# A change to a kernel

A Trainium2 kernel in raw Bass. Each change is traced through the code before it is run; then its result is given, and at the end why.

## The inputs

From the reference program:

~~~python
kernel_name = 'mk_gnn_resnorm_d1_gnn_r8_e929a3'
~~~

The reference program's inputs, by name, type and shape:

~~~text
x: float32 [12500, 64]
src: int32 [412500]
dst: int32 [412500]
edge_attr_18: float32 [412500, 18]
L0_gnn_qkv_w: float32 [64, 128]
L0_gnn_qkv_b: float32 [128]
L0_gnn_k_rpe_w: float32 [18, 32]
L0_gnn_k_rpe_b: float32 [32]
L0_gnn_q_rpe_w: float32 [18, 32]
L0_gnn_q_rpe_b: float32 [32]
L0_gnn_v_rpe_w: float32 [18, 64]
L0_gnn_v_rpe_b: float32 [64]
~~~

## The kernel

This version passes the check below. Parts that the changes do not touch are left out, as marked.

~~~python
import math
from contextlib import ExitStack
import numpy as np
import concourse.bass as bass
from concourse import mybir
F32 = mybir.dt.float32
BF16 = mybir.dt.bfloat16
I16 = mybir.dt.int16
I32 = mybir.dt.int32
ALU = mybir.AluOpType
ACT = mybir.ActivationFunctionType
AX = mybir.AxisListType
P = 128
N, E = 12500, 412500
DIM, H, D = 64, 4, 8
DH, VD = H * D, DIM // H
ATTR = 18
NB = math.ceil(N / P)
NN = NB * P
CT = 4
CE = CT * P
NU = 4
NCH = math.ceil(E / (CE * NU)) * NU
EP = NCH * CE
NT = NCH * CT
KV = DH + DIM
REC = KV + H
WP = 101
WG = NCH // WP
WIN = 96
K_ROWS = WIN + ATTR + 1
FEAT = KV + DH
BIG = 1.0e30
S0 = 56
SP = 16
SUM = 4
RB = 4
GN = 14
SX = 16
RROWS = EP + S0 + SX
XG = 7
assert WP * WG == NCH and NCH % NU == 0 and NB % (2 * XG) == 0 and NT % 32 == 0
def row_of(v):
    return v.rearrange("(a n) -> a n", a=1)
def gnn_kernel(nc, x, xT, src_lin, src_tiles, dst_lin, dst_tiles, attr, qkv_w, qkv_b, k_rpe_w, k_rpe_b,
               q_rpe_w, q_rpe_b, v_rpe_w, v_rpe_b, out):
    lo_dram = nc.dram_tensor("lo_dram", (NCH, CE), BF16, kind="Internal").ap()
    src_dram = nc.dram_tensor("src_dram", (NCH, CE), I16, kind="Internal").ap()
    dl_dram = nc.dram_tensor("dl_dram", (NCH, CE), BF16, kind="Internal").ap()
    win_dram = nc.dram_tensor("win_dram", (NCH,), I32, kind="Internal").ap()
    over_dram = nc.dram_tensor("over_dram", (NCH,), F32, kind="Internal").ap()
    kv_dram = nc.dram_tensor("kv_dram", (NN, KV), F32, kind="Internal").ap()
    rec_dram = nc.dram_tensor("rec_dram", (RROWS, REC), F32, kind="Internal").ap()
    with ExitStack() as keep:
        def kept(name, shape, dt=F32):
            return keep.enter_context(nc.sbuf_tensor(name, shape, dt))
        T = dict(
            iota_row=kept("iota_row", [P, P], BF16),
            iota_f=kept("iota_f", [P, P]),
            iota_p=kept("iota_p", [P, 1]),
            ident=kept("ident", [P, P]),
            later=kept("later", [P, P]),
            q_tab=kept("q_tab", [P, NB, DH]),
            earlier=kept("earlier", [P, P], BF16),
            base=kept("base", [P, NB]),
            deg=kept("deg", [P, NB]),
            w_attr=kept("w_attr", [P, FEAT]),
            win_row=kept("win_row", [1, NCH], I32),
            flag=kept("flag", [1, 1], I32),
        )
        digits = keep.enter_context(ExitStack())
        T["lo_f"] = digits.enter_context(nc.sbuf_tensor("lo_f", [P, NT], F32))
        T["hi_f"] = digits.enter_context(nc.sbuf_tensor("hi_f", [P, NT], F32))
        T["src_f"] = digits.enter_context(nc.sbuf_tensor("src_f", [P, NT], F32))
# ... lines 75 to 79 left out
        attend_stage(nc, T, x, rec_dram, out)
def tables_stage(nc, T, xT, src_lin, src_tiles, dst_lin, qkv_w, qkv_b, k_rpe_w, k_rpe_b,
                 q_rpe_w, q_rpe_b, v_rpe_w, v_rpe_b, lo_dram, src_dram, dl_dram, win_dram, over_dram, kv_dram,
                 rec_dram):
    iota_row, iota_f, iota_p, ident, later = (T[k] for k in ("iota_row", "iota_f", "iota_p", "ident", "later"))
    lo_f, hi_f, src_f, q_tab = (T[k] for k in ("lo_f", "hi_f", "src_f", "q_tab"))
    base, deg, w_attr, earlier = (T[k] for k in ("base", "deg", "w_attr", "earlier"))
    win_row, flag = T["win_row"], T["flag"]
    GT, PAIRS, NG = 16, 8, 2
    SIGNS = 6
    HPAIRS = (GT - SIGNS) // 2
    GROUPS = NT // GT
    NXG = NB // XG
    with ExitStack() as ctx:
        def sb(name, shape, dt=F32):
            return ctx.enter_context(nc.sbuf_tensor(name, shape, dt))
        def sem(name):
            return ctx.enter_context(nc.semaphore(name))
# ... lines 98 to 127 left out
        ps_hist = ctx.enter_context(nc.psum_tensor("ps_hist", [P, 512], F32))
        ps_sign = ctx.enter_context(nc.psum_tensor("ps_sign", [P, 512], F32))
        ps_half = ctx.enter_context(nc.psum_tensor("ps_half", [P, 512], F32))
        ps_row = ctx.enter_context(nc.psum_tensor("ps_row", [P, 512], F32))
        ps_x = [ctx.enter_context(nc.psum_tensor(f"ps_x{i}", [P, 8, P], F32)) for i in range(2)]
        src_in, srcl_in, dst_in = sem("src_in"), sem("srcl_in"), sem("dst_in")
        w_zero, w_in, wq_in, x_ones = sem("w_zero"), sem("w_in"), sem("wq_in"), sem("x_ones")
        iotas, consts, diag = sem("iotas"), sem("consts"), sem("diag")
# ... lines 136 to 151 left out
        def _(sp):
            sp.dma_start(src_i[:, :], src_tiles).then_inc(src_in, 16)
            sp.dma_start(w_qkv[0:DIM, :], qkv_w).then_inc(wq_in, 16)
            sp.dma_start(w_qkv[DIM:DIM + 1, :], row_of(qkv_b)).then_inc(wq_in, 16)
            sp.wait_ge(x_ones, 2)
            for i in range(2):
                sp.dma_start(xt[i][0:DIM, :], xT[:, i * XG * P:(i + 1) * XG * P]).then_inc(x_in[i], 16)
            sp.dma_start(dst_l[:, :, :], dst_lin.rearrange("(p g e) -> p g e", p=WP, g=WG)).then_inc(dst_in, 16)
            sp.dma_start(srcl_i[:, :], src_lin.rearrange("(p t) -> p t", p=P)).then_inc(srcl_in, 16)
            sp.wait_ge(w_zero, 1)
            for c, w, b in ((0, k_rpe_w, k_rpe_b), (DH, v_rpe_w, v_rpe_b), (KV, q_rpe_w, q_rpe_b)):
                n = w.shape[1]
                sp.dma_start(w_attr[WIN:WIN + ATTR, c:c + n], w).then_inc(w_in, 16)
                sp.dma_start(w_attr[K_ROWS - 1:K_ROWS, c:c + n], row_of(b)).then_inc(w_in, 16)
            sp.wait_ge(win_made, 2)
            sp.dma_start(win_dram.rearrange("(p g) -> p g", p=WP), win_i[:, :]).then_inc(win_out, 16)
            sp.dma_start(over_dram.rearrange("(p g) -> p g", p=WP), over[:, :]).then_inc(win_out, 16)
            sp.wait_ge(loc_made, WG)
            sp.dma_start(dl_dram.rearrange("(p g) e -> p g e", p=WP), dst_loc[:, :, :]).then_inc(loc_out, 16)
            sp.wait_ge(win_out, 32)
            sp.dma_start(win_row[:, :], row_of(win_dram)).then_inc(win_in, 16)
            sp.dma_start(over_row[:, :], row_of(over_dram)).then_inc(win_in, 16)
            sp.wait_ge(lo_made, 2)
            sp.dma_start(lo_dram.rearrange("c e -> (c e)").rearrange("(p t) -> p t", p=P), lo_lin[:, :]).then_inc(lo_out, 16)
            sp.dma_start(src_dram.rearrange("c e -> (c e)").rearrange("(p t) -> p t", p=P), src_lin16[:, :]).then_inc(lo_out, 16)
            sp.wait_ge(tail_zero, 1)
            sp.dma_start(rec_dram[EP:RROWS, :], tail[:, :]).then_inc(tail_out, 16)
            def table_out(g, i):
                sp.wait_ge(kv_made, g + 1)
                sp.dma_start(kv_dram[bass.ds(g * XG * P, XG * P), :].rearrange("(b p) f -> p b f", p=P),
                             kvt[i][:, :, :]).then_inc(kv_out[i], 16)
            with sp.Fori(0, NXG // 2 - 1) as it:
                for i in range(2):
                    sp.wait_ge(x_done, 2 * it + i + 1)
                    sp.dma_start(xt[i][0:DIM, :], xT[:, bass.ds((2 * it + 2 + i) * XG * P, XG * P)]).then_inc(x_in[i], 16)
                    table_out(2 * it + i, i)
            for i in range(2):
                table_out(NXG - 2 + i, i)
            for i in range(2):
                sp.wait_ge(kv_out[i], 16 + 16 * (NXG // 2))
            sp.wait_ge(tail_out, 16)
            sp.wait_ge(lo_out, 32)
            sp.wait_ge(loc_out, 16)
            sp.wait_ge(win_in, 32)
            sp.wait_ge(w_in, 16 * n_w)
        @block.gpsimd
        def _(pool):
            pool.iota(iota_i[:, :], pattern=[[1, P]], base=0, channel_multiplier=0).then_inc(iotas, 1)
            pool.iota(iota_pi[:, :], pattern=[[0, 1]], base=0, channel_multiplier=1).then_inc(iotas, 1)
            pool.memset(ident[:, :], 0.0).then_inc(diag, 1)
            pool.memset(later[:, :], 1.0).then_inc(diag, 1)
            pool.memset(earlier[:, :], 1.0).then_inc(diag, 1)
            pool.wait_ge(diag, 3)
            pool.affine_select(out=ident[:, :], in_=ident[:, :], compare_op=ALU.not_equal, fill=1.0,
                               base=0, pattern=[[-1, P]], channel_multiplier=1).then_inc(diag, 1)
            pool.affine_select(out=later[:, :], in_=later[:, :], compare_op=ALU.is_gt, fill=0.0,
                               base=0, pattern=[[1, P]], channel_multiplier=-1).then_inc(diag, 1)
            pool.affine_select(out=earlier[:, :], in_=earlier[:, :], compare_op=ALU.is_gt, fill=0.0,
                               base=0, pattern=[[-1, P]], channel_multiplier=1).then_inc(diag, 1)
            pool.memset(tail[:, :], 0.0).then_inc(tail_zero, 1)
            pool.wait_ge(diag, 6)
        @block.vector
        def _(dve):
            n = 0
            def step(ins):
                nonlocal n
                n += 1
                ins.then_inc(steps, 1)
                dve.wait_ge(steps, n)
            dve.memset(xt[0][DIM:DIM + 1, :], 1.0).then_inc(x_ones, 1)
            dve.memset(xt[1][DIM:DIM + 1, :], 1.0).then_inc(x_ones, 1)
            dve.memset(w_attr[:, :], 0.0).then_inc(w_zero, 1)
            dve.memset(zeros[:, :], 0.0).then_inc(consts, 1)
            dve.memset(ones[:, :], 1.0).then_inc(consts, 1)
            dve.wait_ge(iotas, 2)
            dve.tensor_copy(iota_row[:, :], iota_i[:, :]).then_inc(consts, 1)
            dve.tensor_copy(iota_f[:, :], iota_i[:, :]).then_inc(consts, 1)
            dve.tensor_copy(iota_p[:, :], iota_pi[:, :]).then_inc(consts, 1)
            dve.wait_ge(consts, 5)
            dve.tensor_single_scalar(cols_half[:, :], iota_f[:, 0:NB + 1], -0.5, ALU.add).then_inc(half_made, 1)
# ... lines 232 to 238 left out
            dve.wait_ge(narrowed, 2)
            dve.tensor_copy(src_f[:, :], src_i[:, :]).then_inc(narrowed, 1)
            def one_hots(g, i):
                def tiles(t, pairs, n):
                    return t[:, bass.ds(GT * g, 2 * pairs)].rearrange("p (k a t) -> p k a t", a=1, t=2).broadcast_to((P, pairs, n, 2))
# ... lines 244 to 246 left out
                dve.tensor_tensor(h_hi[i][:, :, :, :], value[:, 0:NB, :].unsqueeze(1).broadcast_to((P, HPAIRS, NB, 2)), tiles(hi_w, HPAIRS, NB),
                                  ALU.is_equal).then_inc(one_rows, 1)
            FIRST = 4
            for g in range(FIRST):
# ... lines 251 to 290 left out
        def _(pe):
            pe.sem_inc(tallied, NG)
            pe.wait_ge(consts, 5)
            for ps in (ps_hist, ps_sign):
                nc.tensor.matmul(ps[:, 0:NB + 1], zeros[:, :], zeros[:, 0:NB + 1], start=True, stop=False,
                                 skip_group_check=True)
            def tally(g, i):
                pe.wait_ge(one_rows, g + 1)
                for k in range(GT - SIGNS):
                    nc.tensor.matmul(ps_hist[:, 0:NB], h_lo[i][:, k // 2, :, k % 2], h_hi[i][:, k // 2, :, k % 2],
                                     start=False, stop=False, skip_group_check=True)
                pe.wait_ge(hi_signs, g + 1)
                for k in range(GT - SIGNS, GT):
                    last = nc.tensor.matmul(ps_sign[:, 0:NB + 1], h_lo[i][:, k // 2, :, k % 2], s_hi[i][:, k - (GT - SIGNS), :],
                                            start=False, stop=False, skip_group_check=True)
                last.then_inc(tallied, 1)
            pe.wait_ge(wq_in, 32)
            with pe.Fori(0, NXG // 2) as it:
                for i in range(2):
                    for b in range(XG):
                        tally(2 * XG * it + XG * i + b, (XG * i + b) % NG)
                        if b == 0:
                            pe.wait_ge(x_in[i], 16 * it + 16)
                            pe.wait_ge(q_read, 2 * it + i + 1)
                        last = nc.tensor.matmul(ps_x[i][:, b, :], xt[i][:, b * P:(b + 1) * P], w_qkv[:, :],
                                                start=True, stop=True)
                    last.then_inc(x_done, 1)
            with pe.Fori(NB // NG, GROUPS // NG) as it:
                for i in range(NG):
                    tally(NG * it + i, i)
            pe.wait_ge(sums_made, 1)
            pe.wait_ge(diag, 6)
            nc.tensor.matmul(ps_row[:, 0:1], later[:, :], incl[:, NB - 1:NB], start=True,
                             stop=True).then_inc(rows_summed, 1)
        @block.scalar
        def _(act):
            act.sem_inc(q_read, 2)
            for i in range(2):
                act.sem_inc(kv_out[i], 16)
            act.wait_ge(narrowed, 2)
            act.activation(lo_f[:, :], lo_w[:, :], ACT.Copy).then_inc(widened, 1)
            act.activation(hi_f[:, :], hi_w[:, :], ACT.Copy).then_inc(widened, 1)
            act.wait_ge(half_made, 1)
            act.activation(ps_half[:, 0:NB + 1], cols_half[:, :], ACT.Copy).then_inc(half_copied, 1)
            act.wait_ge(half_copied, 1)
            act.wait_ge(widened, 2)
            def higher(g, i):
                act.wait_ge(tallied, g + 1)
                for k in range(SIGNS):
                    last = act.activation(s_hi[i][:, k, :], ps_half[:, 0:NB + 1], ACT.Sign, scale=-1.0,
                                          bias=hi_f[:, bass.ds(GT * g + GT - SIGNS + k, 1)])
                last.then_inc(hi_signs, 1)
            def tables(xg, i, turn):
                act.wait_ge(x_done, xg + 1)
                act.wait_ge(kv_out[i], 16 * turn + 16)
                act.activation(kvt[i][:, :, :], ps_x[i][:, 0:XG, DH:DH + KV], ACT.Copy).then_inc(kv_made, 1)
                act.activation(q_tab[:, bass.ds(xg * XG, XG), :], ps_x[i][:, 0:XG, 0:DH], ACT.Copy,
                               scale=float(D) ** -0.5).then_inc(q_read, 1)
            def groups_of(xg, i, turn, before):
                for b in range(XG):
                    higher(XG * xg + b, (XG * i + b) % NG)
                    if b == 1 and before:
                        tables(xg - 1, (i - 1) % 2, turn + (i - 1) // 2)
            groups_of(0, 0, 0, False)
            with act.Fori(0, NXG // 2 - 1) as it:
                groups_of(2 * it + 1, 1, it, True)
                groups_of(2 * it + 2, 0, it + 1, True)
            groups_of(NXG - 1, 1, NXG // 2 - 1, True)
            with act.Fori(NB // NG, NB // NG + 1) as it:
                for i in range(NG):
                    higher(NG * it + i, i)
            tables(NXG - 1, 1, NXG // 2 - 1)
            with act.Fori(NB // NG + 1, GROUPS // NG) as it:
                for i in range(NG):
                    higher(NG * it + i, i)
def sort_stage(nc, T, attr, dst_tiles, lo_dram, src_dram, dl_dram, kv_dram, rec_dram):
    iota_row, iota_p, ident, earlier = (T[k] for k in ("iota_row", "iota_p", "ident", "earlier"))
    lo_f, hi_f, src_f, base, w_attr, win_row, flag = (T[k] for k in ("lo_f", "hi_f", "src_f", "base", "w_attr", "win_row", "flag"))
    with ExitStack() as ctx:
        def sb(name, shape, dt=F32):
            return ctx.enter_context(nc.sbuf_tensor(name, shape, dt))
        def sem(name):
            return ctx.enter_context(nc.semaphore(name))
        dst_i = sb("dst_i", [P, NT], I32)
        lo_b = [sb(f"lo_b{c}", [P, CE], BF16) for c in range(NU)]
        src_b = [sb(f"src_b{c}", [P, CE], I16) for c in range(NU)]
        dst_b = [sb(f"dst_b{c}", [WIN, CE], BF16) for c in range(NU)]
        edge_in = [sb(f"edge_in{c}", [P, CE]) for c in range(NU)]
        w_in = [sb(f"w_in{c}", [P, FEAT]) for c in range(NU)]
        kvg = [sb(f"kvg{c}", [P, CT, KV]) for c in range(NU)]
        dst_x = [sb(f"dst_x{c}", [P, CT], I32) for c in range(NU)]
        lo_hotT = [sb(f"lo_hotT{c}", [P, CE]) for c in range(NU)]
        lo_hot = [sb(f"lo_hot{c}", [P, CT, P], BF16) for c in range(NU)]
        hi_hot = [sb(f"hi_hot{c}", [P, CT, NB], BF16) for c in range(NU)]
        free_rec = [sb(f"free_rec{i}", [P, NB]) for i in range(2)]
        picked = [sb(f"picked{c}", [P, CT, NB]) for c in range(NU)]
        matches = [sb(f"matches{c}", [P, CT, P], BF16) for c in range(NU)]
        rank = [sb(f"rank{c}", [P, CT]) for c in range(NU)]
        first = [sb(f"first{c}", [P, CT]) for c in range(NU)]
        place_i = [sb(f"place_i{c}", [P, CT], I32) for c in range(NU)]
        recs = [sb(f"recs{c}", [P, CT, REC]) for c in range(NU)]
        qk = [sb(f"qk{i}", [P, CT, DH]) for i in range(2)]
        def pb(name, shape):
            return ctx.enter_context(nc.psum_tensor(name, shape, F32))
        ps_const = pb("ps_const", [P, 4, P])
        ps_cnt = pb("ps_cnt", [P, 512])
        ps_feat = [pb(f"ps_feat{c}", [P, CT, FEAT]) for c in range(NU)]
        ps_look = [pb(f"ps_look{i}", [P, CT, P]) for i in range(2)]
        slots_set, dst_in = sem("slots_set"), sem("sort_dst_in")
        loaded = [sem(f"loaded{c}") for c in range(NU)]
        lo_hotT_made, dst_hotT_made, hots_made, ranked = sem("lo_hotT_made"), sem("dst_hotT_made"), sem("hots_made"), sem("ranked")
        kv_got = [sem(f"kv_got{c}") for c in range(NU)]
        gathers = sem("kv_gathers")
        feats, kv_copied, dotted, filled = sem("feats"), sem("kv_copied"), sem("dotted"), sem("filled")
        counted, table_ready, looked, placed = sem("counted"), sem("table_ready"), sem("looked"), sem("placed")
        scattered = [sem(f"scattered{c}") for c in range(NU)]
        units_sent = sem("units_sent")
        LOADS = {False: 16 * 5, True: 16 * 3}
        def steps(eng, step):
            for u in range(NU):
                step(u, u, 0)
            with eng.Fori(1, NCH // NU - 1) as it:
                for j in range(NU):
                    step(NU * it + j, j, it)
            for u in range(NCH - NU, NCH):
                step(u, u % NU, u // NU)
        def starts(u, n):
            return isinstance(u, int) and u < n
        def ends(u, n):
            return isinstance(u, int) and u >= NCH - n
        def slot(j, turn, back):
            return (j - back) % NU, turn + (j - back) // NU
        def load_loop(sp, general):
            if general:
                sp.dma_start(dst_i[:, :], dst_tiles).then_inc(dst_in, 16)
            def step(u, j, turn):
                if not starts(u, NU):
                    sp.wait_ge(ranked, u - NU + 1)
                    sp.wait_ge(feats, u - NU + 1)
                at_u = bass.ds(u, 1)
                sp.dma_start(edge_in[j][WIN:WIN + ATTR, :].rearrange("a (j e) -> a j e", j=CT),
                             attr[at_u, :, :].rearrange("u (j a) e -> a (u j) e", j=CT)).then_inc(loaded[j], 16)
                sp.dma_start(lo_b[j][:, :], spread(lo_dram, u, P)).then_inc(loaded[j], 16)
                sp.dma_start(src_b[j][:, :], spread(src_dram, u, P)).then_inc(loaded[j], 16)
                if not general:
                    sp.dma_start(dst_b[j][:, :], spread(dl_dram, u, WIN)).then_inc(loaded[j], 16)
                    w = sp.value_load(win_row[0:1, at_u], min_val=0, max_val=NN - WIN)
                    sp.dma_start(w_in[j][0:WIN, 0:KV], kv_dram[bass.ds(w, WIN), :]).then_inc(loaded[j], 16)
            steps(sp, step)
        def send_loop(pool, general):
            def gather(u, j, turn):
                pool.wait_ge(dst_hotT_made, u + 1)
                pool.sem_inc(gathers, 1)
                for m in range(CT):
                    pool.indirect_dma_start(kvg[j][:, m, :], None, kv_dram,
                                            bass.IndirectOffsetOnAxis(dst_x[j][:, m:m + 1], 0)).then_inc(kv_got[j], 16)
            def send(u, j):
                pool.wait_ge(filled, 2 * u + 2)
                pool.sem_inc(units_sent, 1)
                for m in range(CT):
                    pool.indirect_dma_start(rec_dram[:, :], bass.IndirectOffsetOnAxis(place_i[j][:, m:m + 1], 0),
                                            recs[j][:, m, :], None).then_inc(scattered[j], 16)
            def step(u, j, turn):
                if general:
                    gather(u, j, turn)
                if not starts(u, 2):
                    send(u - 2, slot(j, turn, 2)[0])
            steps(pool, step)
            for u in range(NCH - 2, NCH):
                send(u, u % NU)
            for j in range(NU):
                pool.wait_ge(scattered[j], 16 * CT * (NCH // NU))
        def vector_loop(dve, general):
            def turned(u, j, turn):
                dve.wait_ge(loaded[j], LOADS[general] * turn + LOADS[general])
                dve.tensor_scalar(lo_hotT[j][:, :], lo_b[j][:, :], iota_p[:, 0:1], None, ALU.is_equal).then_inc(lo_hotT_made, 1)
            def at_dst(u, j):
                if general:
                    dve.tensor_copy(dst_x[j][:, :], dst_i[:, bass.ds(u * CT, CT)]).then_inc(dst_hotT_made, 1)
                else:
                    dve.tensor_scalar(edge_in[j][0:WIN, :], dst_b[j][:, :], iota_p[0:WIN, 0:1], None,
                                      ALU.is_equal).then_inc(dst_hotT_made, 1)
            def hots(u, j):
                tiles = bass.ds(u * CT, CT)
                dve.tensor_tensor(lo_hot[j][:, :, :], lo_f[:, tiles].unsqueeze(2).broadcast_to((P, CT, P)),
                                  ps_const[:, 0:1, :].broadcast_to((P, CT, P)), ALU.is_equal)
                dve.tensor_tensor(hi_hot[j][:, :, :], hi_f[:, tiles].unsqueeze(2).broadcast_to((P, CT, NB)),
                                  ps_const[:, 0:1, 0:NB].broadcast_to((P, CT, NB)), ALU.is_equal).then_inc(hots_made, 1)
            def ranks(u, j):
                for m in range(CT):
                    last = dve.scalar_tensor_tensor(
                        matches[j][:, m, :], src_b[j][:, P * m:P * (m + 1)], src_f[:, bass.ds(u * CT + m, 1)], ps_const[:, 1, :],
                        ALU.is_equal, ALU.mult, accum_out=rank[j][:, m:m + 1])
                last.then_inc(ranked, 1)
            def pick(u, j, m):
                if m == 0:
                    dve.wait_ge(looked, u + 1)
                ins = dve.tensor_tensor_reduce(
                    out=picked[j][:, m, :], in0=hi_hot[j][:, m, :], in1=ps_look[j % 2][:, m, 0:NB], scale=1.0, scalar=0.0,
                    op0=ALU.mult, op1=ALU.add, accum_out=first[j][:, m:m + 1])
                if m == CT - 1:
                    ins.then_inc(placed, 1)
            def dots(u, j):
                dve.wait_ge(kv_copied, u + 1)
                dve.wait_ge(placed, u + 1)
                dve.wait_ge(ranked, u + 1)
                dve.tensor_tensor(place_i[j][:, :], first[j][:, :], rank[j][:, :], ALU.add).then_inc(filled, 1)
                dve.tensor_tensor(qk[j % 2][:, :, :], ps_feat[j][:, :, KV:FEAT], recs[j][:, :, 0:DH], ALU.mult).then_inc(dotted, 1)
                dve.wait_ge(dotted, u + 1)
                dve.tensor_reduce(recs[j][:, :, KV:REC], qk[j % 2][:, :, :].rearrange("p j (h d) -> p j h d", h=H),
                                  AX.X, ALU.add).then_inc(filled, 1)
            def step(u, j, turn):
                ahead, ahead_turn = slot(j, turn, -1)
                behind, _ = slot(j, turn, 1)
                before, _ = slot(j, turn, 2)
                if not ends(u, 1):
                    turned(u + 1, ahead, ahead_turn)
                if not starts(u, 1):
                    pick(u - 1, behind, 0)
                    pick(u - 1, behind, 1)
                if not ends(u, 1):
                    at_dst(u + 1, ahead)
                if not starts(u, 1):
                    pick(u - 1, behind, 2)
                    pick(u - 1, behind, 3)
                if not ends(u, 1):
                    hots(u + 1, ahead)
                    ranks(u + 1, ahead)
                if not starts(u, 2):
                    dots(u - 2, before)
            if general:
                dve.wait_ge(dst_in, 16)
            turned(0, 0, 0)
            at_dst(0, 0)
            hots(0, 0)
            ranks(0, 0)
            steps(dve, step)
            for m in range(CT):
                pick(NCH - 1, (NCH - 1) % NU, m)
            for u in range(NCH - 2, NCH):
                dots(u, u % NU)
        def tensor_loop(pe, general):
            def step(u, j, turn):
                for m in range(CT):
                    t = CT * u + m
                    if m == 0:
                        pe.wait_ge(hots_made, u + 1)
                    pe.wait_ge(table_ready, t + 1)
                    nc.tensor.matmul(ps_cnt[:, 0:NB], lo_hot[j][:, m, :], hi_hot[j][:, m, :], start=False, stop=False,
                                     skip_group_check=True).then_inc(counted, 1)
                    if m == 0:
                        pe.wait_ge(lo_hotT_made, u + 1)
                        if not starts(u, 2):
                            pe.wait_ge(placed, u - 1)
                    last = nc.tensor.matmul(ps_look[j % 2][:, m, 0:NB], lo_hotT[j][:, P * m:P * (m + 1)], free_rec[m % 2][:, :],
                                            start=True, stop=True)
                    if m == CT - 1:
                        last.then_inc(looked, 1)
                    if m == 0:
                        pe.wait_ge(loaded[j], LOADS[general] * turn + LOADS[general])
                        if general:
                            pe.wait_ge(kv_got[j], 16 * CT * turn + 16 * CT)
                        else:
                            pe.wait_ge(dst_hotT_made, u + 1)
                        if not starts(u, NU):
                            pe.wait_ge(dotted, u - NU + 1)
                    tile = slice(P * m, P * (m + 1))
                    if general:
                        nc.tensor.matmul(ps_feat[j][:, m, :], edge_in[j][WIN:K_ROWS, tile], w_in[j][WIN:K_ROWS, :],
                                         start=True, stop=False)
                        last = nc.tensor.matmul(ps_feat[j][:, m, 0:KV], ident[:, :], kvg[j][:, m, :], start=False, stop=True)
                    else:
                        last = nc.tensor.matmul(ps_feat[j][:, m, :], edge_in[j][0:K_ROWS, tile], w_in[j][0:K_ROWS, :],
                                                start=True, stop=True)
                    if m == CT - 1:
                        last.then_inc(feats, 1)
            steps(pe, step)
        def scalar_loop(act, general):
            def records(u, j, turn):
                act.wait_ge(feats, u + 1)
                if not starts(u, NU):
                    act.wait_ge(scattered[j], 16 * CT * turn)
                act.activation(recs[j][:, :, 0:KV], ps_feat[j][:, :, 0:KV], ACT.Copy).then_inc(kv_copied, 1)
            def step(u, j, turn):
                for m in range(CT):
                    act.wait_ge(counted, CT * u + m + 1)
                    act.activation(free_rec[(m + 1) % 2][:, :], ps_cnt[:, 0:NB], ACT.Copy).then_inc(table_ready, 1)
                    if m == 0 and not starts(u, 1):
                        before, before_turn = slot(j, turn, 1)
                        records(u - 1, before, before_turn)
            steps(act, step)
            records(NCH - 1, (NCH - 1) % NU, NCH // NU - 1)
        def both_ways(eng, loop):
            general = eng.value_load(flag[0:1, 0:1], min_val=0, max_val=1)
            with eng.If(general < 1):
                loop(eng, False)
            with eng.Else():
                loop(eng, True)
        block = ctx.enter_context(nc.Block())
        @block.sync
        def _(sp):
            sp.wait_ge(slots_set, 2 * NU)
            both_ways(sp, load_loop)
        @block.gpsimd
        def _(pool):
            both_ways(pool, send_loop)
        @block.vector
        def _(dve):
            for c in range(NU):
                dve.memset(edge_in[c][WIN:P, :], 1.0).then_inc(slots_set, 1)
                dve.tensor_copy(w_in[c][:, :], w_attr[:, :]).then_inc(slots_set, 1)
            dve.tensor_copy(ps_const[:, 0, :], iota_row[:, :]).then_inc(slots_set, 1)
            dve.tensor_copy(ps_const[:, 1, :], earlier[:, :]).then_inc(slots_set, 1)
            dve.wait_ge(slots_set, 2 * NU + 2)
            both_ways(dve, vector_loop)
        @block.tensor
        def _(pe):
            nc.tensor.matmul(ps_cnt[:, 0:NB], ident[:, :], base[:, :], start=True, stop=False, skip_group_check=True)
            both_ways(pe, tensor_loop)
        @block.scalar
        def _(act):
            act.activation(free_rec[0][:, :], base[:, :], ACT.Copy).then_inc(table_ready, 1)
            both_ways(act, scalar_loop)
def spread(table, chunk, rows):
    return table[bass.ds(chunk, 1), :].partition_broadcast(rows).rearrange("p a e -> p (a e)")
def attend_stage(nc, T, x, rec_dram, out):
    iota_f, ident, q_tab, base, deg = (T[k] for k in ("iota_f", "ident", "q_tab", "base", "deg"))
    with ExitStack() as ctx:
        def sb(name, shape, dt=F32):
            return ctx.enter_context(nc.sbuf_tensor(name, shape, dt))
        def sem(name):
            return ctx.enter_context(nc.semaphore(name))
        def pb(name, shape):
            return ctx.enter_context(nc.psum_tensor(name, shape, F32))
        more_dram = nc.dram_tensor("more_dram", (NB,), I32, kind="Internal").ap()
# ... lines 626 to 661 left out
        ends, eps_set, rooted, normed, y_out = sem("ends"), sem("eps_set"), sem("rooted"), sem("normed"), sem("y_out")
# ... lines 663 to 671 left out
        MORE = 16
        def steps(eng, step):
            for b in range(2):
                step(b, b, 0)
            with eng.Fori(0, (NB - 2 - RB) // RB) as it:
                for j in range(RB):
                    step(RB * it + 2 + j, 2 + j, it)
            for b in range(NB - RB, NB):
                step(b, b % RB, b // RB)
        def is_last(b, n):
            return isinstance(b, int) and b >= NB - n
        def is_first(b, n):
            return isinstance(b, int) and b < n
        def by_head(t):
            return t.rearrange("p (h d) -> p h d", h=H)
        def further(eng, b, passes, one):
            m = eng.value_load(more[0:1, bass.ds(b, 1)], min_val=0, max_val=EP)
            with eng.If(m > 0):
# ... lines 690 to 698 left out
        def _(sp):
            sp.dma_start(y[:, :, :], x.rearrange("(b p) f -> p b f", p=P)).then_inc(x_in, 16)
            sp.wait_ge(more_made, 1)
            sp.dma_start(more_dram.rearrange("(b a) -> b a", a=1), more_i[:, :]).then_inc(more_out, 16)
            sp.wait_ge(more_out, 16)
            sp.dma_start(more[:, :], row_of(more_dram)).then_inc(more_in, 16)
            full = N // P
            for g in range(NB // GN):
                sp.wait_ge(normed, g + 1)
                b0, b1 = g * GN, min((g + 1) * GN, full)
                sp.dma_start(out[b0 * P:b1 * P, :].rearrange("(b p) f -> p b f", p=P), y[:, b0:b1, :]).then_inc(y_out, 16)
            sp.dma_start(out[full * P:N, :], y[0:N - full * P, full, :]).then_inc(y_out, 16)
            sp.wait_ge(y_out, 16 * (NB // GN + 1))
        @block.gpsimd
        def _(pool):
            def gather(r, b):
                pool.tensor_copy(idx[r][:, :], start_i[:, bass.ds(b, 1)]).then_inc(idx_made, 1)
                pool.wait_ge(idx_made, b + 1)
                pool.sem_inc(gathers, 1)
                pool.indirect_dma_start(rec[r][:, :, :].rearrange("p s f -> p (s f)"), None, rec_dram[:, :],
                                        bass.IndirectOffsetOnAxis(idx[r][:, 0:1], 0)).then_inc(rec_in[r], 16)
            def edge_part(r, b, turn):
                i = r % 2
                if not is_first(b, 2):
                    pool.wait_ge(with_known, b - 1)
                pool.tensor_tensor(beyond[i][:, :], iota_f[:, 0:S0], deg[:, bass.ds(b, 1)].broadcast_to((P, S0)),
                                   ALU.subtract).then_inc(beyond_made, 1)
                pool.wait_ge(beyond_made, b + 1)
                pool.sem_inc(masks, 1)
                pool.tensor_scalar(past[i][:, :], beyond[i][:, :], 0.0, -BIG, ALU.is_ge, ALU.mult).then_inc(past_made, 1)
                pool.wait_ge(rec_in[r], 16 * turn + 16)
                pool.wait_ge(past_made, b + 1)
                pool.tensor_tensor(known[i][:, :, :].rearrange("p h s -> p s h"), rec[r][:, :, KV:REC],
                                   past[i][:, :].unsqueeze(2).broadcast_to((P, S0, H)), ALU.add).then_inc(known_made, 1)
            def add_on(b, j):
                r, i = j % RB, j % 2
                row = y[:, bass.ds(b, 1), :].rearrange("p a f -> p (a f)")
                pool.wait_ge(whole, b + 1)
                pool.wait_ge(den_inv, b + 1)
                pool.tensor_tensor(by_head(acc[i][:, :]), by_head(acc[i][:, :]),
                                   den[r][:, :].unsqueeze(2).broadcast_to((P, H, VD)), ALU.mult).then_inc(scaled, 1)
                pool.wait_ge(scaled, b + 1)
                pool.tensor_tensor(row, acc[i][:, :], row, ALU.add).then_inc(added, 1)
            def step(b, j, turn):
                r = j % RB
                if not is_first(b, 2):
                    further(pool, b - 2, passes, gather_more)
                    add_on(b - 2, j - 2)
                if not is_last(b, 2):
                    edge_part((j + 2) % RB, b + 2, turn + (j + 2) // RB)
                if not is_last(b, RB):
                    pool.wait_ge(dve_spent, b + 1)
                    gather(r, b + RB)
            def gather_more(done):
                pool.wait_ge(xi_made, done + 1)
                pool.sem_inc(gathers, 1)
                pool.indirect_dma_start(rec_x[:, :, :].rearrange("p s f -> p (s f)"), None, rec_dram[:, :],
                                        bass.IndirectOffsetOnAxis(idx_x[:, 0:1], 0)).then_inc(xr_in, 16)
            pool.sem_inc(added, 2)
            pool.wait_ge(start_made, 1)
            for b in range(RB):
                gather(b, b)
            edge_part(0, 0, 0)
            edge_part(1, 1, 0)
            pool.wait_ge(x_in, 16)
            pool.wait_ge(more_in, 16)
            passes = count(pool, "pool_passes")
            steps(pool, step)
            for b in range(NB - 2, NB):
                further(pool, b, passes, gather_more)
                add_on(b, b)
        @block.tensor
        def _(pe):
            nc.tensor.transpose(ps_deg, deg[:, :], ident[:, :]).then_inc(deg_up, 1)
            def step(b, j, turn):
                i = j % 2
                pe.wait_ge(dve_spent, b + 1)
                for k in range(0, S0, SUM):
                    last = nc.tensor.matmul(ps_sum[i][:, 0:SUM, :], ident[:, :], msg[i][:, k:k + SUM, :], start=(k == 0),
                                            stop=(k + SUM == S0))
                last.then_inc(summed, 1)
            steps(pe, step)
# ... lines 781 to 867 left out
            def step(b, j, turn):
                r, i = j % RB, j % 2
                nothing = lambda: None
                dot, total, edge, top = (nothing,) * 4 if is_last(b, 1) else logit_ops(b + 1, j + 1, turn + (j + 1) // RB)
                gather_sums, more_and_safe, invert = (nothing,) * 3 if is_first(b, 2) else sum_ops(b - 2, j - 2)
                gather_sums()
                dot()
                more_and_safe()
                dve.wait_ge(expd, b + 1)
                products_of_values(dve, rec[r], ps_prob[i][:, :, 0:S0], msg[i], 0, S0 // 2)
                total()
                invert()
                products_of_values(dve, rec[r], ps_prob[i][:, :, 0:S0], msg[i], S0 // 2, S0).then_inc(dve_spent, 1)
                edge()
                top()
# ... lines 883 to 914 left out
            def softmax(b, j):
                act.wait_ge(topped, b + 1)
                exps(ps_prob[j % 2][:, :, 0:S0], ps_lg[j % 2][:, :, 0:S0], neg[j % RB], den[j % RB], expd)
# ... lines 918 to 921 left out
            def step(b, j, turn):
                if not is_last(b, 2):
                    query(b + 2, j + 2)
                if not is_first(b, 2):
                    further(act, b - 2, passes, one_more)
                if not is_last(b, 1):
                    softmax(b + 1, j + 1)
                if not is_first(b, 2):
                    statistics(b - 2)
# ... lines 931 to 955 left out
def kernel(x, src, dst, edge_attr_18, L0_gnn_qkv_w, L0_gnn_qkv_b, L0_gnn_k_rpe_w, L0_gnn_k_rpe_b,
# ... lines 957 to 978 left out
    for name, a in arrays.items():
        a = np.ascontiguousarray(a)
        feed[f"in_{name}"] = a
        args.append(nc.dram_tensor(f"in_{name}", a.shape, mybir.dt.from_np(a.dtype), kind="ExternalInput").ap())
    args.append(nc.dram_tensor("out_y", (N, DIM), F32, kind="ExternalOutput").ap())
# ... lines 984 to 987 left out
~~~

## The check

Each version is built for the chip and then run in the instruction-level simulator with its race detector on. The run must end, and the outputs must be finite and agree with the reference within bounds. A version can fail by a data race, a semaphore race, a deadlock, NaN or inf, wrong values, a read of memory that it has not written, or a refusal by the build. The simulator fills memory that was never written with NaN and refuses most reads of bytes that still belong to an earlier tile.

## Change 1, to the kernel above

~~~diff
--- before.py
+++ after.py
@@ -61,7 +61,6 @@
             ident=kept("ident", [P, P]),
             later=kept("later", [P, P]),
             q_tab=kept("q_tab", [P, NB, DH]),
-            earlier=kept("earlier", [P, P], BF16),
             base=kept("base", [P, NB]),
             deg=kept("deg", [P, NB]),
             w_attr=kept("w_attr", [P, FEAT]),
@@ -83,7 +82,7 @@
                  rec_dram):
     iota_row, iota_f, iota_p, ident, later = (T[k] for k in ("iota_row", "iota_f", "iota_p", "ident", "later"))
     lo_f, hi_f, src_f, q_tab = (T[k] for k in ("lo_f", "hi_f", "src_f", "q_tab"))
-    base, deg, w_attr, earlier = (T[k] for k in ("base", "deg", "w_attr", "earlier"))
+    base, deg, w_attr = (T[k] for k in ("base", "deg", "w_attr"))
     win_row, flag = T["win_row"], T["flag"]
     GT, PAIRS, NG = 16, 8, 2
     SIGNS = 6
@@ -200,16 +199,13 @@
             pool.iota(iota_pi[:, :], pattern=[[0, 1]], base=0, channel_multiplier=1).then_inc(iotas, 1)
             pool.memset(ident[:, :], 0.0).then_inc(diag, 1)
             pool.memset(later[:, :], 1.0).then_inc(diag, 1)
-            pool.memset(earlier[:, :], 1.0).then_inc(diag, 1)
-            pool.wait_ge(diag, 3)
+            pool.wait_ge(diag, 2)
             pool.affine_select(out=ident[:, :], in_=ident[:, :], compare_op=ALU.not_equal, fill=1.0,
                                base=0, pattern=[[-1, P]], channel_multiplier=1).then_inc(diag, 1)
             pool.affine_select(out=later[:, :], in_=later[:, :], compare_op=ALU.is_gt, fill=0.0,
                                base=0, pattern=[[1, P]], channel_multiplier=-1).then_inc(diag, 1)
-            pool.affine_select(out=earlier[:, :], in_=earlier[:, :], compare_op=ALU.is_gt, fill=0.0,
-                               base=0, pattern=[[-1, P]], channel_multiplier=1).then_inc(diag, 1)
             pool.memset(tail[:, :], 0.0).then_inc(tail_zero, 1)
-            pool.wait_ge(diag, 6)
+            pool.wait_ge(diag, 4)
         @block.vector
         def _(dve):
             n = 0
@@ -319,7 +315,7 @@
                 for i in range(NG):
                     tally(NG * it + i, i)
             pe.wait_ge(sums_made, 1)
-            pe.wait_ge(diag, 6)
+            pe.wait_ge(diag, 4)
             nc.tensor.matmul(ps_row[:, 0:1], later[:, :], incl[:, NB - 1:NB], start=True,
                              stop=True).then_inc(rows_summed, 1)
         @block.scalar
@@ -364,7 +360,7 @@
                 for i in range(NG):
                     higher(NG * it + i, i)
 def sort_stage(nc, T, attr, dst_tiles, lo_dram, src_dram, dl_dram, kv_dram, rec_dram):
-    iota_row, iota_p, ident, earlier = (T[k] for k in ("iota_row", "iota_p", "ident", "earlier"))
+    iota_p, ident, later = (T[k] for k in ("iota_p", "ident", "later"))
     lo_f, hi_f, src_f, base, w_attr, win_row, flag = (T[k] for k in ("lo_f", "hi_f", "src_f", "base", "w_attr", "win_row", "flag"))
     with ExitStack() as ctx:
         def sb(name, shape, dt=F32):
@@ -384,7 +380,13 @@
         hi_hot = [sb(f"hi_hot{c}", [P, CT, NB], BF16) for c in range(NU)]
         free_rec = [sb(f"free_rec{i}", [P, NB]) for i in range(2)]
         picked = [sb(f"picked{c}", [P, CT, NB]) for c in range(NU)]
-        matches = [sb(f"matches{c}", [P, CT, P], BF16) for c in range(NU)]
+        matches = [sb(f"matches{c}", [P, CT, CE], BF16) for c in range(NU)]
+        minus_p = sb("minus_p", [P, 1])
+        ident_b = sb("ident_b", [P, P], BF16)
+        ones_b = sb("ones_b", [P, P], BF16)
+        number_b = sb("number_b", [P, P], BF16)
+        later_b = sb("later_b", [P, P], BF16)
+        one = sb("one", [P, 1])
         rank = [sb(f"rank{c}", [P, CT]) for c in range(NU)]
         first = [sb(f"first{c}", [P, CT]) for c in range(NU)]
         place_i = [sb(f"place_i{c}", [P, CT], I32) for c in range(NU)]
@@ -392,13 +394,15 @@
         qk = [sb(f"qk{i}", [P, CT, DH]) for i in range(2)]
         def pb(name, shape):
             return ctx.enter_context(nc.psum_tensor(name, shape, F32))
-        ps_const = pb("ps_const", [P, 4, P])
+        ps_const = ctx.enter_context(nc.psum_tensor("ps_const", [P, 8, P], BF16))
         ps_cnt = pb("ps_cnt", [P, 512])
         ps_feat = [pb(f"ps_feat{c}", [P, CT, FEAT]) for c in range(NU)]
         ps_look = [pb(f"ps_look{i}", [P, CT, P]) for i in range(2)]
         slots_set, dst_in = sem("slots_set"), sem("sort_dst_in")
+        const_in, consts_up = sem("const_in"), sem("consts_up")
         loaded = [sem(f"loaded{c}") for c in range(NU)]
         lo_hotT_made, dst_hotT_made, hots_made, ranked = sem("lo_hotT_made"), sem("dst_hotT_made"), sem("hots_made"), sem("ranked")
+        lo_off, dst_off = sem("lo_off"), sem("dst_off")
         kv_got = [sem(f"kv_got{c}") for c in range(NU)]
         gathers = sem("kv_gathers")
         feats, kv_copied, dotted, filled = sem("feats"), sem("kv_copied"), sem("dotted"), sem("filled")
@@ -461,25 +465,22 @@
             for j in range(NU):
                 pool.wait_ge(scattered[j], 16 * CT * (NCH // NU))
         def vector_loop(dve, general):
-            def turned(u, j, turn):
-                dve.wait_ge(loaded[j], LOADS[general] * turn + LOADS[general])
-                dve.tensor_scalar(lo_hotT[j][:, :], lo_b[j][:, :], iota_p[:, 0:1], None, ALU.is_equal).then_inc(lo_hotT_made, 1)
             def at_dst(u, j):
                 if general:
                     dve.tensor_copy(dst_x[j][:, :], dst_i[:, bass.ds(u * CT, CT)]).then_inc(dst_hotT_made, 1)
-                else:
-                    dve.tensor_scalar(edge_in[j][0:WIN, :], dst_b[j][:, :], iota_p[0:WIN, 0:1], None,
-                                      ALU.is_equal).then_inc(dst_hotT_made, 1)
             def hots(u, j):
                 tiles = bass.ds(u * CT, CT)
                 dve.tensor_tensor(lo_hot[j][:, :, :], lo_f[:, tiles].unsqueeze(2).broadcast_to((P, CT, P)),
                                   ps_const[:, 0:1, :].broadcast_to((P, CT, P)), ALU.is_equal)
                 dve.tensor_tensor(hi_hot[j][:, :, :], hi_f[:, tiles].unsqueeze(2).broadcast_to((P, CT, NB)),
                                   ps_const[:, 0:1, 0:NB].broadcast_to((P, CT, NB)), ALU.is_equal).then_inc(hots_made, 1)
-            def ranks(u, j):
+            def ranks(u, j, turn):
+                dve.wait_ge(loaded[j], LOADS[general] * turn + LOADS[general])
                 for m in range(CT):
+                    before = P * (m + 1)
                     last = dve.scalar_tensor_tensor(
-                        matches[j][:, m, :], src_b[j][:, P * m:P * (m + 1)], src_f[:, bass.ds(u * CT + m, 1)], ps_const[:, 1, :],
+                        matches[j][:, m, 0:before], src_b[j][:, 0:before], src_f[:, bass.ds(u * CT + m, 1)],
+                        ps_const[:, CT - m:CT + 1, :].rearrange("p a e -> p (a e)"),
                         ALU.is_equal, ALU.mult, accum_out=rank[j][:, m:m + 1])
                 last.then_inc(ranked, 1)
             def pick(u, j, m):
@@ -503,27 +504,20 @@
                 ahead, ahead_turn = slot(j, turn, -1)
                 behind, _ = slot(j, turn, 1)
                 before, _ = slot(j, turn, 2)
-                if not ends(u, 1):
-                    turned(u + 1, ahead, ahead_turn)
                 if not starts(u, 1):
-                    pick(u - 1, behind, 0)
-                    pick(u - 1, behind, 1)
+                    for m in range(CT):
+                        pick(u - 1, behind, m)
                 if not ends(u, 1):
                     at_dst(u + 1, ahead)
-                if not starts(u, 1):
-                    pick(u - 1, behind, 2)
-                    pick(u - 1, behind, 3)
-                if not ends(u, 1):
                     hots(u + 1, ahead)
-                    ranks(u + 1, ahead)
+                    ranks(u + 1, ahead, ahead_turn)
                 if not starts(u, 2):
                     dots(u - 2, before)
             if general:
                 dve.wait_ge(dst_in, 16)
-            turned(0, 0, 0)
             at_dst(0, 0)
             hots(0, 0)
-            ranks(0, 0)
+            ranks(0, 0, 0)
             steps(dve, step)
             for m in range(CT):
                 pick(NCH - 1, (NCH - 1) % NU, m)
@@ -531,29 +525,27 @@
                 dots(u, u % NU)
         def tensor_loop(pe, general):
             def step(u, j, turn):
+                pe.wait_ge(hots_made, u + 1)
+                pe.wait_ge(table_ready, u + 1)
                 for m in range(CT):
-                    t = CT * u + m
-                    if m == 0:
-                        pe.wait_ge(hots_made, u + 1)
-                    pe.wait_ge(table_ready, t + 1)
-                    nc.tensor.matmul(ps_cnt[:, 0:NB], lo_hot[j][:, m, :], hi_hot[j][:, m, :], start=False, stop=False,
-                                     skip_group_check=True).then_inc(counted, 1)
-                    if m == 0:
-                        pe.wait_ge(lo_hotT_made, u + 1)
-                        if not starts(u, 2):
-                            pe.wait_ge(placed, u - 1)
-                    last = nc.tensor.matmul(ps_look[j % 2][:, m, 0:NB], lo_hotT[j][:, P * m:P * (m + 1)], free_rec[m % 2][:, :],
+                    last = nc.tensor.matmul(ps_cnt[:, 0:NB], lo_hot[j][:, m, :], hi_hot[j][:, m, :], start=False, stop=False,
+                                            skip_group_check=True)
+                last.then_inc(counted, 1)
+                pe.wait_ge(lo_hotT_made, u + 1)
+                if not starts(u, 2):
+                    pe.wait_ge(placed, u - 1)
+                for m in range(CT):
+                    last = nc.tensor.matmul(ps_look[j % 2][:, m, 0:NB], lo_hotT[j][:, P * m:P * (m + 1)], free_rec[j % 2][:, :],
                                             start=True, stop=True)
-                    if m == CT - 1:
-                        last.then_inc(looked, 1)
-                    if m == 0:
-                        pe.wait_ge(loaded[j], LOADS[general] * turn + LOADS[general])
-                        if general:
-                            pe.wait_ge(kv_got[j], 16 * CT * turn + 16 * CT)
-                        else:
-                            pe.wait_ge(dst_hotT_made, u + 1)
-                        if not starts(u, NU):
-                            pe.wait_ge(dotted, u - NU + 1)
+                last.then_inc(looked, 1)
+                pe.wait_ge(loaded[j], LOADS[general] * turn + LOADS[general])
+                if general:
+                    pe.wait_ge(kv_got[j], 16 * CT * turn + 16 * CT)
+                else:
+                    pe.wait_ge(dst_hotT_made, u + 1)
+                if not starts(u, NU):
+                    pe.wait_ge(dotted, u - NU + 1)
+                for m in range(CT):
                     tile = slice(P * m, P * (m + 1))
                     if general:
                         nc.tensor.matmul(ps_feat[j][:, m, :], edge_in[j][WIN:K_ROWS, tile], w_in[j][WIN:K_ROWS, :],
@@ -562,8 +554,7 @@
                     else:
                         last = nc.tensor.matmul(ps_feat[j][:, m, :], edge_in[j][0:K_ROWS, tile], w_in[j][0:K_ROWS, :],
                                                 start=True, stop=True)
-                    if m == CT - 1:
-                        last.then_inc(feats, 1)
+                last.then_inc(feats, 1)
             steps(pe, step)
         def scalar_loop(act, general):
             def records(u, j, turn):
@@ -571,13 +562,34 @@
                 if not starts(u, NU):
                     act.wait_ge(scattered[j], 16 * CT * turn)
                 act.activation(recs[j][:, :, 0:KV], ps_feat[j][:, :, 0:KV], ACT.Copy).then_inc(kv_copied, 1)
+            def offsets(u, j, turn):
+                act.wait_ge(loaded[j], LOADS[general] * turn + LOADS[general])
+                if not starts(u, NU):
+                    act.wait_ge(looked, u - NU + 1)
+                act.activation(lo_hotT[j][:, :], lo_b[j][:, :], ACT.Abs, bias=minus_p[:, 0:1]).then_inc(lo_off, 1)
+                if not general:
+                    act.activation(edge_in[j][0:WIN, :], dst_b[j][:, :], ACT.Abs, bias=minus_p[0:WIN, 0:1]).then_inc(dst_off, 1)
+            def turned(u, j):
+                act.wait_ge(lo_off, u + 1)
+                act.activation(lo_hotT[j][:, :], lo_hotT[j][:, :], ACT.Relu, scale=-1.0, bias=one[:, 0:1]).then_inc(lo_hotT_made, 1)
+                if not general:
+                    act.wait_ge(dst_off, u + 1)
+                    act.activation(edge_in[j][0:WIN, :], edge_in[j][0:WIN, :], ACT.Relu, scale=-1.0,
+                                   bias=one[0:WIN, 0:1]).then_inc(dst_hotT_made, 1)
             def step(u, j, turn):
-                for m in range(CT):
-                    act.wait_ge(counted, CT * u + m + 1)
-                    act.activation(free_rec[(m + 1) % 2][:, :], ps_cnt[:, 0:NB], ACT.Copy).then_inc(table_ready, 1)
-                    if m == 0 and not starts(u, 1):
-                        before, before_turn = slot(j, turn, 1)
-                        records(u - 1, before, before_turn)
+                ahead, ahead_turn = slot(j, turn, -2)
+                if not ends(u, 2):
+                    offsets(u + 2, ahead, ahead_turn)
+                act.wait_ge(counted, u + 1)
+                act.activation(free_rec[(j + 1) % 2][:, :], ps_cnt[:, 0:NB], ACT.Copy).then_inc(table_ready, 1)
+                if not ends(u, 2):
+                    turned(u + 2, ahead)
+                if not starts(u, 1):
+                    before, before_turn = slot(j, turn, 1)
+                    records(u - 1, before, before_turn)
+            for u in range(2):
+                offsets(u, u, 0)
+                turned(u, u)
             steps(act, step)
             records(NCH - 1, (NCH - 1) % NU, NCH // NU - 1)
         def both_ways(eng, loop):
@@ -599,17 +611,27 @@
             for c in range(NU):
                 dve.memset(edge_in[c][WIN:P, :], 1.0).then_inc(slots_set, 1)
                 dve.tensor_copy(w_in[c][:, :], w_attr[:, :]).then_inc(slots_set, 1)
-            dve.tensor_copy(ps_const[:, 0, :], iota_row[:, :]).then_inc(slots_set, 1)
-            dve.tensor_copy(ps_const[:, 1, :], earlier[:, :]).then_inc(slots_set, 1)
+            dve.tensor_copy(ident_b[:, :], ident[:, :]).then_inc(const_in, 1)
+            dve.memset(ones_b[:, :], 1.0).then_inc(const_in, 1)
+            dve.tensor_copy(number_b[:, :], iota_p[:, :].broadcast_to((P, P))).then_inc(const_in, 1)
+            dve.tensor_copy(later_b[:, :], later[:, :]).then_inc(const_in, 1)
+            dve.tensor_scalar(minus_p[:, :], iota_p[:, :], -1.0, None, ALU.mult).then_inc(slots_set, 1)
+            dve.memset(one[:, :], 1.0).then_inc(slots_set, 1)
             dve.wait_ge(slots_set, 2 * NU + 2)
+            dve.wait_ge(consts_up, 1)
             both_ways(dve, vector_loop)
         @block.tensor
         def _(pe):
             nc.tensor.matmul(ps_cnt[:, 0:NB], ident[:, :], base[:, :], start=True, stop=False, skip_group_check=True)
+            pe.wait_ge(const_in, 4)
+            for k, turned in enumerate((number_b,) + (ones_b,) * (CT - 1) + (later_b,)):
+                last = nc.tensor.transpose(ps_const[:, k, :], turned[:, :], ident_b[:, :])
+            last.then_inc(consts_up, 1)
             both_ways(pe, tensor_loop)
         @block.scalar
         def _(act):
             act.activation(free_rec[0][:, :], base[:, :], ACT.Copy).then_inc(table_ready, 1)
+            act.wait_ge(slots_set, 2 * NU + 2)
             both_ways(act, scalar_loop)
 def spread(table, chunk, rows):
     return table[bass.ds(chunk, 1), :].partition_broadcast(rows).rearrange("p a e -> p (a e)")
~~~

### Trace

**Step 1. The hunks in order.**
- `earlier` (BF16 SBUF) is dropped. Its memset and affine_select go, and `diag` thresholds become 2 and 4.
- `sort_stage` unpacks `later` in place of `iota_row` and `earlier`.
- `matches` widens to `[P, CT, CE]`. New SBUF: `minus_p`, `ident_b`, `ones_b`, `number_b`, `later_b`, `one`.
- `ps_const` becomes BF16 `[P, 8, P]`. New semaphores: `const_in`, `consts_up`, `lo_off`, `dst_off`.
- DVE loses `turned` and the non-general `at_dst`. `ranks` spans all earlier tiles of the chunk and takes over the `loaded` wait.
- PE counts, looks up and projects whole chunks. `counted` and `table_ready` step once per chunk, and `free_rec` is indexed by `j % 2`.
- ACT gains `offsets` (Abs) and `turned` (Relu), two chunks ahead.
- Setup: DVE makes the constants, PE transposes them, and ACT waits for `slots_set` 10.

**Step 2. `diag`.** Two memsets give 2, the wait takes 2, and two affine_selects give 4. The pool and PE waits of 4 are both reachable. Lines 98 to 127 and 232 to 290 are partly unseen; no printed line still names `earlier` or waits for 6.

**Step 3. Space.** PSUM: `ps_const` is 8·128·2 = 2048 B, one bank; with `ps_cnt`, four `ps_feat` and two `ps_look` that makes eight banks. SBUF: NCH = 808 and NT = 3232. Kept tensors come to about 58 KB (`lo_f`, `hi_f`, `src_f` are 38784 B of it), and the sort stage to about 89 KB with `matches` at 16384 B. That is far below the roughly 208 KiB usable.

**Step 4. Are the constants right and legal?** PE writes `nc.tensor.transpose(ps_const[:, k, :], turned[:, :], ident_b[:, :])`, BF16 in and BF16 out. The Trainium skill's PSUM page says transposes write the input dtype uncast, and that elements land in place when runs are even and start on 4 bytes; here runs are 128 elements at offsets 256·k. Nothing accumulates in that bank.

`number_b[p, i] = p`, so slot 0 holds i on every partition, exact in BF16. Slots 1 to 3 are ones. `later[p, i] = 1` for i > p, so its transpose in slot 4 is 1 for i < p, the old `earlier`.

PE waits `const_in` 4, which has exactly four DVE increments. DVE waits `consts_up` 1 before reading. Each DVE instruction that reads `ps_const` has only that one PSUM tensor input.

**Step 5. Does the new rank match a table updated per chunk?** At m = 0 the mask is slot 4, width 128. At m = 1 it is slots 3 and 4, width 256. At m = 3 it is slots 1 to 4, width 512, against `src_b[j][:, 0:512]`. So rank counts equal sources in earlier tiles plus earlier ones in the same tile.

Lookup at chunk u reads `free_rec[j % 2]`. ACT at chunk u writes `free_rec[(j + 1) % 2]` after `counted` u+1, so chunk u sees base plus chunks 0..u-1. At u = 0 it is `free_rec[0]` = base. At u = 5 (j = 1) slot 1 was written by ACT step 4. First plus rank is the old place.

**Step 6. Is `ps_cnt` or `free_rec` overwritten early?** PE counts chunk u after `table_ready` u+1: one initial increment plus ACT steps 0..u-1, so the copy out has finished. ACT writing `free_rec[(u+1)%2]` could hit lookup u-1. `counted` u+1 comes from chunk u's last count, behind lookup u-1 on PE, and the TensorE page states matmuls complete in program order. Closed by `act.wait_ge(counted, u + 1)`.

**Step 7. Do ACT's one-hots hold?** Relu(1 - |lo - p|) over integers is 1 at equality and 0 otherwise. Window offsets that BF16 rounds remain integers, and large ones give 0. `minus_p` and `one` are increments 9 and 10 of `slots_set`, and ACT waits 2·4+2 = 10. Relu reads the Abs result in place only after `lo_off` or `dst_off` reaches u+1. The count is right from u = 0, since the prologue does chunks 0 and 1, and step u does u+2 until u = 805.

**Step 8. Does Abs overwrite `edge_in[j][0:WIN]` while PE still reads chunk u-4?** `looked` ≥ u-3 does not cover the projection, which follows the lookup on PE. But offsets also waits `loaded[j]`, and SP issued those loads only after `sp.wait_ge(feats, u - NU + 1)`, set by that projection's last matmul. At u = 4: feats ≥ 1, then `loaded[0]` ≥ 160, then Abs. Ordered through SP.

The reverse: SP refills `lo_b`, `dst_b` for u+4 after feats u+1. PE reached that after `lo_hotT_made` and `dst_hotT_made` u+1, which ACT raises after reading both. `src_b` remains guarded by `ranked`.

**Step 9. Moved DVE writes.** `at_dst` and `hots` now precede the `loaded` wait. Does `hots(4)` at step 3 race with PE reading `lo_hot[0]` for chunk 0? `pick(2)` first waits `looked` 3, raised by PE step 2, past chunk 0's counts. For `dst_x[0]` in the general branch, PE step 0 waited `kv_got[0]` 64 before reaching step 2, so the gathers have consumed it. In general, `looked` ≥ u puts PE past steps up to u-2, which includes u-3. `hi_hot`'s other reader, `pick`, is earlier on DVE itself.

**Step 10. Deadlock?** First trips: ACT prologue needs only initial loads; PE step 0 needs `hots_made` 1, `table_ready` 1, `lo_hotT_made` 1. ACT step 0 loads offsets(2) freely.

Middle, ACT step 10: offsets(12) needs loads of chunk 12, thus feats 9 and ranked 9. PE step 8 needs `lo_hotT_made` 9 (ACT step 6), `table_ready` 9 (ACT step 7), `placed` 7 and `dotted` 5, all from earlier DVE steps. `counted` 11 needs PE step 9 finished, with `placed` 8 (DVE step 8) and `dotted` 6 (DVE step 7, needing records(5) from ACT step 6). records(9) needs feats 10, from PE step 9, already passed. Every edge points backwards.

Last: steps 806 and 807 skip offsets; records(807) needs feats 808; pool drains `scattered` at 64·202. It ends.

**Step 11. `dst_hotT_made` has two producers.** DVE raises it in the general branch and ACT in the other; all engines branch on the same `flag`, so only one set executes.

**Step 12. Weighing.** No fault was found. The riskiest new access is ACT's Abs into `edge_in[j][0:WIN]`, closed by the `loaded[j]` wait through SP's `feats` wait; next is `hots` ahead of its load wait, closed by `pick`'s `looked` wait. Residual doubt is in unseen lines and the BF16 PSUM transpose in the builder. The forecast is a pass.

Verdict before the run: it passes the check (chance of passing: 86 in 100).

### Result

The version passed the check. It also gave the right result on a Trainium2 chip.

## Why change 1 passed

A near version failed with a data race:

~~~text
RaceCondition: Single-core race (core 0)
WRITE(matches0) without proper synchronization with prior op WRITE(matches0) which is DVE instruction #463, but this WRITE is only synchronized with DVE instructions through #462.
[cut]
~~~

From that version to this one:

~~~diff
--- before.py
+++ after.py
@@ -381,5 +381,5 @@
         free_rec = [sb(f"free_rec{i}", [P, NB]) for i in range(2)]
         picked = [sb(f"picked{c}", [P, CT, NB]) for c in range(NU)]
-        matches = [sb(f"matches{c}", [P, CT, CE], BF16) for c in range(2)]
+        matches = [sb(f"matches{c}", [P, CT, CE], BF16) for c in range(NU)]
         minus_p = sb("minus_p", [P, 1])
         ident_b = sb("ident_b", [P, P], BF16)
@@ -480,5 +480,5 @@
                     before = P * (m + 1)
                     last = dve.scalar_tensor_tensor(
-                        matches[j % 2][:, m, 0:before], src_b[j][:, 0:before], src_f[:, bass.ds(u * CT + m, 1)],
+                        matches[j][:, m, 0:before], src_b[j][:, 0:before], src_f[:, bass.ds(u * CT + m, 1)],
                         ps_const[:, CT - m:CT + 1, :].rearrange("p a e -> p (a e)"),
                         ALU.is_equal, ALU.mult, accum_out=rank[j][:, m:m + 1])
~~~

The rule, from the message and the language's same-engine rule: a second DVE write to the same bytes must follow a wait covering the first or an explicit drain; queue order is not counted. The closest place is `matches`, rewritten whole chunks later by `ranks`.

Here `matches[j]` has NU = 4 slots, so chunk v reuses chunk v-4's. `ranks` waits for `loaded[j]`, and SP issued those loads only after `sp.wait_ge(ranked, u - NU + 1)`. `dots` for v-4 also ran `dve.wait_ge(ranked, u + 1)`, one step earlier. For chunk 4 at step 3, `ranked` 1 has been observed by `dots(0)` at step 2.

The near version used `matches[j % 2]`, so chunk 2 at step 1 reuses chunk 0's slot. No `dots` has run. The newest cover is `pick(0)`'s `looked` 1, which through PE reaches `hots_made` 1: only the last `hots(0)` instruction, immediately before `ranks(0)`. That fits "through #462" with #463 the next DVE instruction, likely the first write of `ranks(0)`. The message does not name the later write; likely `ranks(2)`. No printed line reads `matches`; the near version's effect on a chip is not run.

The trace in hindsight. Steps 6, 8 and 10 carried the forecast: `counted`, the SP `feats` chain and the deadlock trace recount correctly. The weak spot is coverage. Step 3 counts `matches` only as bytes; no step asks which wait separates two writes of one slot, which is where the near version broke. Step 9 closes `hi_hot` with "is earlier on DVE itself", which is queue order alone; a wait that serves is `dve.wait_ge(placed, u + 1)` in `dots(0)` at step 2, before `hots(4)` at step 3. Step 2 rests partly on left-out lines. The result settles the doubt about the BF16 transpose into `ps_const`: it was accepted and gave right values on the chip.

To carry over. When a chunked loop's scratch buffer is rewritten by DVE with no drain between the writes, find the wait whose increment, on a compute instruction, comes at or after the earlier write, and count how many chunks behind it runs; the slot count must be at least that distance.
